# A change to a kernel

A Trainium2 kernel in raw Bass. Each change is traced through the code before it is run; then its result is given, and at the end why.

## The inputs

From the reference program:

~~~python
kernel_name = 'mk_xattn_ffn_d1_seqx_r8_a7a450'
~~~

The reference program's inputs, by name, type and shape:

~~~text
x: float32 [16, 128, 256]
ctx_1024: float32 [16, 128, 128]
L0_xattn_Wq: float32 [256, 2048]
L0_xattn_Wk: float32 [128, 2048]
L0_xattn_Wv: float32 [128, 2048]
L0_xattn_Wo: float32 [2048, 256]
L0_xattn_gq: float32 [128]
L0_xattn_gk: float32 [128]
L0_ffn_w_gate: float32 [1024, 256]
L0_ffn_w_up: float32 [1024, 256]
L0_ffn_w_down: float32 [256, 1024]
L0_ffn_ln_weight: float32 [1024]
~~~

## The kernel

This version passes the check below. Parts that the changes do not touch are left out, as marked.

~~~python
from contextlib import ExitStack
import concourse.bass as bass
from concourse import mybir
from concourse.alu_op_type import AluOpType as ALU
F32 = mybir.dt.float32
F16 = mybir.dt.float16
ACT = mybir.ActivationFunctionType
AX_X = mybir.AxisListType.X
P = 128
B, SQ, DM = 16, 128, 256
SKV, CD = 128, 128
H, D = 16, 128
INNER = H * D
FF = 1024
KT = DM // P
G, HG = 4, 4
GW = HG * D
NT = B * G
FJ = FF // P
ATT_EPS = 1e-5
LN_EPS = 1e-5
Q_EPS = 1e-5
RMS_EPS = 1e-6
TINY = 1e-15
ROUND = 12582912.0
TOP = 4096.0
H_SCALE = 256.0
Q_SHIFT = 2.0 ** -13
SQ_SHIFT = 2.0 ** -21
K_SCALE = 256.0
P_SCALE = 32768.0
O_SHIFT = 2.0 ** -15
TOP_A = 2.0 ** 15
SUM_SHIFT = 2.0 ** -3
AT_SSQ, AT_S, AT_X, AT_O, AT_E = 1, 3, 4, 6, 7
AT_T, AT_GU, AT_HT, AT_DN, AT_FO = 1, 2, 5, 6, 7
FFN_AT = NT + AT_X - AT_GU - 1
F_CHUNKS = 12
FW = 3 * KT * FF // F_CHUNKS
PREP_AT = NT - 2
ROOTS_ON, CENTER_ON = 1, 2
LN_FIRST = (PREP_AT - AT_E - 1) // G
XB = 4
W_CHUNKS = 6
A_AT = {3: (0, 4), 4: (4, 6), 5: (6, 8)}
TOT_AT = 2
SQ_AT = {0: (0, 2), 1: (2, 4), 2: (4, 6)}
STAT_AT = {1: (1, 2), 2: (2, 3), 3: (3, 4)}
ROOT_AT = {1: (1, 2), 3: (2, 4)}
APPLY_AT = {0: (2, 4), 2: (4, 8), 4: (8, 12), 6: (12, 16)}
LN_AT = {'first': (0, 1), 0: (1, 2), 2: (2, 3), 3: (3, 4), 4: (4, 5), 5: (5, 6), 6: (6, 8)}
C_AT = {2: (0, 1), 3: (1, 4)}
ABS_AT = {5: 0, 6: 1, 7: 2}
LN_BANK = (0, 1, 0, 0, 0, 0, 0, 1)
SLOTS = 4
def build_program(nc, xP, ctxP, ctxT, wqP, wk, wvP, woP, gq, gk, wgP, wuP, wdP, lnw, out):
    stack = ExitStack()
    with stack:
        def sb(name, shape, dt=F32):
            return stack.enter_context(nc.sbuf_tensor(name, shape, dt))
        def pb(name, shape, dt=F32):
            return stack.enter_context(nc.psum_tensor(name, shape, dt))
        def sem(name):
            return stack.enter_context(nc.semaphore(name))
# ... lines 65 to 85 left out
        qhl = sb("qhl", [P, 4, 2, GW], F16)
        phl = sb("phl", [P, 2, 2, GW], F16)
        pT = sb("pT", [P, 2, 2, GW], F16)
        ohl = sb("ohl", [P, 2, 2, GW], F16)
# ... lines 90 to 110 left out
        epsk = sb("epsk", [P, 2])
        mulq = sb("mulq", [P, 1])
        osc = sb("osc", [P, 1])
        tmp = sb("tmp", [P, 8])
        kjunk = sb("kjunk", [P, GW], F16)
        kss = sb("kss", [P, 2, HG])
        kqe = sb("kqe", [P, 2, 2 * HG])
        rkq = sb("rkq", [P, 4, 2 * HG])
        qsq = work[:, 2 * GW:4 * GW].rearrange("p (s n) -> p s n", s=2)
        smax_sb = sb("smax", [P, 2, HG])
        nbias = sb("nbias", [P, 2, HG])
        pe = work[:, 4 * GW:6 * GW].rearrange("p (s n) -> p s n", s=2)
        pn = work[:, 6 * GW:8 * GW].rearrange("p (s n) -> p s n", s=2)
        psm = sb("psm", [P, 2, HG])
        rinv = sb("rinv", [P, 2, HG])
        pss = sb("pss", [P, 2, HG])
        hf = work[:, 0:XB * DM].rearrange("p (s n) -> p s n", s=XB)
        junk0 = work[:, 6 * GW:8 * GW].bitcast(F16)
        junk1 = wvo[:, 0:2 * GW].bitcast(F16)
        def hf_of(b):
            return hf[:, b % XB, :]
        KQ = pb("KQ", [P, 2 * GW])
        SO = pb("SO", [P, 2 * GW])
        QB = KQ[:, GW:2 * GW]
        SB, OB = SO[:, 0:GW], SO[:, GW:2 * GW]
        TK = pb("TK", [P, 2 * GW], F16)
        EB = pb("EB", [P, 512])
        TM = pb("TM", [P, 2 * GW])
        TPf, MB = TM[:, 0:GW], TM[:, GW:2 * GW]
        TKf = TK[:, :].bitcast(F32)
        KB = (KQ[:, 0:GW], TKf)
        c_psum = TPf[:, 16:16 + 2 * HG].rearrange("p (s h) -> p s h", s=2)
        smax_ps = TPf[:, 0:2 * HG].rearrange("p (s h) -> p s h", s=2)
        def smax_of(b, s):
            return smax_sb[:, s, :] if isinstance(b, int) and b < 2 else smax_ps[:, s, :]
        A_banks = (OB, EB[:, :])
        LN_banks = (TPf, EB[:, :], OB, SB)
# ... lines 148 to 189 left out
        khi_ok = sem("khi_ok")
        klo_ok = sem("klo_ok")
        kT_in = [sem(f"kT_in{i}") for i in range(2)]
        root_ok = sem("root_ok")
        q_ps = sem("q_ps")
        qhi_ok = sem("qhi_ok")
        qlo_ok = sem("qlo_ok")
        qsq_ok = sem("qsq_ok")
        ssq_ps = sem("ssq_ps")
        qse_ok = sem("qse_ok")
        s_ps = sem("s_ps")
        smax_ok = sem("smax_ok")
        nb_ok = sem("nb_ok")
        exp_ok = sem("exp_ok")
        rinv_ok = sem("rinv_ok")
        pss_ok = sem("pss_ok")
        pn_ok = sem("pn_ok")
        phi_ok = sem("phi_ok")
        plo_ok = sem("plo_ok")
        pT_in = [sem(f"pT_in{i}") for i in range(2)]
        o_ps = sem("o_ps")
        ohi_ok = sem("ohi_ok")
        olo_ok = sem("olo_ok")
        e_ps = sem("e_ps")
        x1_ok = sem("x1_ok")
        absum = sb("absum", [P, 3])
        wmean = sb("wmean", [P, 3])
        cst_ok = sem("cst_ok")
        winv = sb("winv", [P, F_CHUNKS])
        wm127 = sb("wm127", [P, 3])
        rmse = sb("rmse", [P, 1])
# ... lines 221 to 237 left out
        def slots(ap, n):
            return ap.rearrange("p (s n) -> p s n", s=n)
# ... lines 240 to 285 left out
        def straight(step, lo, hi):
            for s in range(lo, hi):
                step(s // G, s % G)
        def steps(eng, fill, early, step, drain, ffn):
            straight(fill, 0, G)
            straight(early, G, 2 * G)
            with eng.Fori(2, 2 + F_CHUNKS) as b:
                for g in range(G):
                    step(b, g)
            straight(drain, G * (2 + F_CHUNKS), FFN_AT)
            for s in range(2 * G):
                if FFN_AT + s < NT + AT_E + 1:
                    drain((FFN_AT + s) // G, (FFN_AT + s) % G)
                ffn(s // G, s % G)
            with eng.Fori(2, B // G) as b:
# ... lines 301 to 303 left out
        def live(b, g, off, n=NT):
            return not isinstance(b, int) or 0 <= G * b + g - off < n
        def now(b, g):
            return G * b + g if isinstance(b, int) else -1
        def batch(b, g, off):
            return b + (g - off) // G
        def need(eng, s, b, g, off, back=0):
            k = g - off + 1 - back
            if isinstance(b, int):
                if G * b + k > 0:
                    eng.wait_ge(s, G * b + k)
            else:
                eng.wait_ge(s, b * G + k)
        def need_dma(eng, s, b, g, off, back=0):
            k = g - off - back
            if isinstance(b, int):
                if G * b + k >= 0:
                    eng.wait_ge(s, 16 * ((G * b + k) // 2 + 1))
            else:
                eng.wait_ge(s, b * (8 * G) + 16 * (k // 2 + 1))
        def pairs(matmul, out, left, right, start, stop):
            for n, (i, j) in enumerate(((0, 0), (0, 1), (1, 0))):
                last = matmul(out, lhsT=left(i), rhs=right(j), start=start and n == 0, stop=stop and n == 2)
            return last
        def heads(ap):
            return ap.rearrange("p (h n) -> p h n", h=HG)
        def spread(ap, n):
            return ap.rearrange("p (h a) -> p h a", a=1).to_broadcast([P, HG, n])
        def part(n, c):
            return lambda i: (wks[:, i, c] if n == "k" else wqs[:, i, :, c])
        def group_cols(g):
            return slice(g * GW, (g + 1) * GW)
        def c_cols(g):
            return lambda i: cTs[:, i, group_cols(g)]
        def k_split(g):
            return part("k", group_cols(g)), wk_f[:, group_cols(g)], 5 if g else 2
        def q_split(g):
            return part("q", group_cols(g)), wq_f[:, g, :, :], 4 if g else 0
        splits = [q_split(0), (c_cols(0), cT_f[:, group_cols(0)], 1), k_split(0)]
        for g in range(1, G):
# ... lines 344 to 346 left out
        HI_AT = {'start': (0, 3), 1: (3, 9), 2: (9, 11), 4: (11, 12)}
        LO_AT = {'start': (0, 1, 2), 0: (3, 4, 5, 6, 7), 1: (8,), 5: (9, 10), 6: (11,)}
        W_SPLIT, CT_SPLIT = 9, 12
        ln_parts = (slice(0, LN_FIRST), slice(LN_FIRST, B))
        @block.sync
        def _(sp):
            def x_load(i):
                c = slice(XB * i, XB * i + XB)
                sp.dma_start(xs[:, c, :], xP[:, c, :]).then_inc(x_in[i], 16)
# ... lines 356 to 367 left out
            def k_transpose(t):
                if 1 <= t <= NT:
                    k = t - 1
                    sp.wait_ge(klo_ok, k + 1)
                    if k >= 2:
                        sp.wait_ge(s_ps, k - 1)
                    sp.dma_start_transpose(kT[:, k % 2, :, :].rearrange("p a (h n) -> p (a h) n", h=HG),
                                           khl[:, k % 2, :, :].rearrange("p a n -> p (a n)")).then_inc(kT_in[k % 2], 16)
            for t in range(NT + 4):
# ... lines 377 to 387 left out
                if t >= 4:
# ... lines 389 to 392 left out
                    sp.dma_start_transpose(pT[:, k % 2, :, :].rearrange("p a (h n) -> p (a h) n", h=HG),
                                           phl[:, k % 2, :, :].rearrange("p a n -> p (a n)")).then_inc(pT_in[k % 2], 16)
                if t < NT - 1:
                    k_transpose(t)
# ... lines 397 to 402 left out
        def _(pool):
# ... lines 404 to 417 left out
            def roots(lo, hi):
                pool.wait_ge(stats, hi)
                c = slice(XB * lo, XB * hi)
                pool.tensor_tensor(rstd[:, c], rstd[:, c], negh[:, c], ALU.pow).then_inc(rstd_ok, 1)
            roots(0, 1)
            def c_low(i):
                c = slice(XB * i, XB * i + XB)
                pool.wait_ge(c_hi, i + 1)
                pool.tensor_tensor(cs[:, 1, c, :], c_f[:, c, :], cs[:, 0, c, :], ALU.subtract).then_inc(c_lo, 1)
            def ffn_roots(i):
                c = ln_parts[i]
                pool.wait_ge(f_va, i + 1)
                pool.tensor_tensor(fvar[:, c], fvar[:, c], negh[:, c], ALU.pow).then_inc(f_rs, 1)
            def ffn_roots_first(b, g):
                if now(b, g) == PREP_AT + ROOTS_ON:
                    ffn_roots(0)
            def roots_at(b, g):
                if now(b, g) in ROOT_AT:
                    roots(*ROOT_AT[now(b, g)])
            def A_root(b, g):
                if now(b, g) == TOT_AT:
                    pool.wait_ge(totA_ok, 1)
                    pool.tensor_tensor(nrmA[:, :], nrmA[:, :], negh[:, 0:2], ALU.pow).then_inc(nrmA_ok, 1)
            def p_scaled(b, g):
                if live(b, g, AT_X):
                    s = (g - AT_X) % 2
                    need(pool, rinv_ok, b, g, AT_X)
                    need(pool, plo_ok, b, g, AT_X, 2)
                    pool.tensor_tensor(heads(pn[:, s, :]), heads(pe[:, s, :]), spread(rinv[:, s, :], SKV),
                                       ALU.mult).then_inc(pn_ok, 1)
            def kq_roots(b, g):
                if live(b, g, 0, NT + 1):
                    if live(b, g, 0):
                        need(pool, kse_ok, b, g, 0)
                    need(pool, qse_ok, b, g, 1)
                    need(pool, klo_ok, b, g, 0, 4)
                    need(pool, exp_ok, b, g, 0, 5)
                    pool.tensor_tensor(rkq[:, g % 4, :], kqe[:, g % 2, :], negh[:, 0:2 * HG],
                                       ALU.pow).then_inc(root_ok, 1)
            def c_lows(b, g):
                for i in range(*C_AT.get(now(b, g), (0, 0))):
                    c_low(i)
            def p_low(b, g):
                if live(b, g, AT_X):
                    s = (g - AT_X) % 2
                    need(pool, phi_ok, b, g, AT_X)
                    need_dma(pool, pT_in[s], b, g, AT_X, 2)
                    pool.tensor_tensor(phl[:, s, 1, :], pn[:, s, :], phl[:, s, 0, :],
                                       ALU.subtract).then_inc(plo_ok, 1)
            def fill(b, g):
                A_root(b, g)
                c_lows(b, g)
                roots_at(b, g)
                kq_roots(b, g)
            def early(b, g):
                c_lows(b, g)
                roots_at(b, g)
                p_scaled(b, g)
                p_low(b, g)
                A_root(b, g)
                kq_roots(b, g)
            def step(b, g):
                p_scaled(b, g)
                kq_roots(b, g)
                p_low(b, g)
            def drain(b, g):
                ffn_roots_first(b, g)
                p_scaled(b, g)
                kq_roots(b, g)
                p_low(b, g)
            def ffn(b, g):
# ... lines 489 to 493 left out
                if live(b, g, 3, B):
# ... lines 495 to 503 left out
                    pool.tensor_tensor(hrr[:, r, :], hva[:, r, :], negh[:, 0:1],
                                       ALU.pow).then_inc(f_rr, 1)
                if now(b, g) == G + 2:
                    ffn_roots(1)
# ... lines 508 to 520 left out
        def _(act):
# ... lines 522 to 524 left out
            def copy_scaled(o, i, s):
                return act.activation(o, i, ACT.Copy, scale=s)
            def ln_high(at):
                for i in range(*LN_AT.get(at, (0, 0))):
                    act.wait_ge(hT_ps, i + 1)
                    act.copy(hT[:, 0, :, 2 * i * SQ:(2 * i + 2) * SQ],
                             LN_banks[LN_BANK[i]].rearrange("p (k n) -> p k n", k=KT)).then_inc(hhi_ok, 1)
            def absolutes(i, s, src, o):
                act.wait_ge(s, 16)
                act.wait_ge(asum_ok, i)
                act.activation(junk0[:, 0:src.shape[1]], src, ACT.Abs, scale=SUM_SHIFT, accum_out=o).then_inc(asum_ok, 1)
# ... lines 536 to 539 left out
            def split(at):
                for dst, src, n in splits[slice(*HI_AT.get(at, (0, 0)))]:
                    if n > 3:
                        act.wait_ge(scl_ok, 2)
                    copy_scaled(dst(0), src, scl[:, n:n + 1]).then_inc(w_hi, 1)
            split("start")
            absolutes(2, wk_in[1], wk_f[:, GW:INNER], amax2[:, 1:2])
            def c_high(i):
                c = slice(XB * i, XB * i + XB)
                act.wait_ge(c_in, 16)
                copy_scaled(cs[:, 0, c, :], c_f[:, c, :], scl[:, 1:2])
                copy_scaled(c_f[:, c, :], c_f[:, c, :], scl[:, 1:2]).then_inc(c_hi, 1)
            def A_out(at):
                for i in range(*A_AT.get(at, (0, 0))):
                    act.wait_ge(A_ps, i + 1)
                    act.wait_ge(Ascl_ok, 1)
                    copy_scaled(As[:, 0, 2 * i:2 * i + 2, :], A_banks[i % 2].rearrange("p (h n) -> p h n", h=2),
                                sclA[:, 0:1]).then_inc(A_hi, 1)
            def ln_highs(b, g):
                if now(b, g) > 0:
                    ln_high(now(b, g) - 1)
            def c_highs(b, g):
                for i in range(*C_AT.get(now(b, g), (0, 0))):
                    c_high(i)
            def ffn_round(b, g):
                if not isinstance(b, int) and g == 0:
                    c = bass.ds((b - 2) * FW, FW)
                    act.wait_ge(wscl_ok, 1)
                    act.activation(stage[:, c], stage[:, c], ACT.Identity,
                                   scale=winv[:, bass.ds(b - 2, 1)], bias=roundc[:, 0:1]).then_inc(wr_ok, 1)
            def exponentials(b, g):
                if live(b, g, AT_X):
                    s = (g - AT_X) % 2
                    need(act, nb_ok, b, g, AT_X)
                    need(act, pn_ok, b, g, AT_X, 2)
                    for h in range(HG):
                        c = slice(h * SKV, (h + 1) * SKV)
                        ins = act.activation(pe[:, s, c], SB[:, c], ACT.Exp,
                                             scale=rkq[:, (g - AT_X + 1) % 4, HG + h:HG + h + 1],
                                             bias=nbias[:, s, h:h + 1], accum_out=psm[:, s, h:h + 1])
                    ins.then_inc(exp_ok, 1)
            def splits_at(b, g):
                split(now(b, g))
            def ffn_absolutes(b, g):
                if now(b, g) in ABS_AT:
                    i = ABS_AT[now(b, g)]
                    act.wait_ge(ffn_in, 48)
                    act.wait_ge(A_ps, H // 2)
                    act.wait_ge(wsum_ok, i)
                    act.activation(junk1, stage[:, i * 2048:(i + 1) * 2048], ACT.Abs,
                                   accum_out=absum[:, i:i + 1]).then_inc(wsum_ok, 1)
            def q_pieces(b, g):
                if live(b, g, 0):
                    s = g % 2
                    need(act, q_ps, b, g, 0)
                    need(act, ssq_ps, b, g, 0, 2)
                    act.activation(qsq[:, s, :], QB, ACT.Square, scale=SQ_SHIFT).then_inc(qsq_ok, 1)
                    need(act, s_ps, b, g, 0, 4)
                    if now(b, g) == 0:
                        act.wait_ge(scales_ok, 1)
                    copy_scaled(qhl[:, g, 0, :], QB, gcol[:, 0:1]).then_inc(qhi_ok, 1)
            def k_squares(b, g):
                if live(b, g, 0):
                    s = g % 2
                    need(act, k_ps, b, g, 0)
                    need(act, kse_ok, b, g, 0, 2)
                    need(act, ksq_ok, b, g, 0, 1)
                    for h in range(HG):
                        c = slice(h * D, (h + 1) * D)
                        ins = act.activation(kjunk[:, c], KB[s][:, c], ACT.Square, accum_out=kss[:, s, h:h + 1])
                    ins.then_inc(ksq_ok, 1)
            def A_outs(b, g):
                A_out(now(b, g))
            def o_high(b, g):
                if live(b, g, AT_O):
                    s = (g - AT_O) % 2
                    need(act, o_ps, b, g, AT_O)
                    need(act, e_ps, b, g, AT_O, 2)
                    act.activation(ohl[:, s, 0, :], OB, ACT.Copy, scale=O_SHIFT).then_inc(ohi_ok, 1)
            def fill(b, g):
                ffn_absolutes(b, g)
                splits_at(b, g)
                c_highs(b, g)
                q_pieces(b, g)
                ln_highs(b, g)
                k_squares(b, g)
                A_outs(b, g)
            def early(b, g):
                ln_highs(b, g)
                splits_at(b, g)
                exponentials(b, g)
                q_pieces(b, g)
                A_outs(b, g)
                ffn_absolutes(b, g)
                k_squares(b, g)
                c_highs(b, g)
                o_high(b, g)
            def step(b, g):
                ffn_round(b, g)
                exponentials(b, g)
                q_pieces(b, g)
                k_squares(b, g)
                o_high(b, g)
            def drain(b, g):
                exponentials(b, g)
                q_pieces(b, g)
                k_squares(b, g)
                o_high(b, g)
            def ffn(b, g):
                if now(b, g) == 0:
                    act.wait_ge(f_nm, 1)
                    act.wait_ge(q_ps, NT)
                if live(b, g, AT_HT + 1, B):
                    s = (g - AT_HT - 1) % 2
                    if now(b, g) == AT_HT + 1:
                        act.wait_ge(plo_ok, NT)
                    need(act, f_hT_ps, b, g, AT_HT + 1)
                    need(act, f_y, b, g, AT_HT + 1, 2)
                    act.activation(hqT[:, s, :, :], SO[:, :].rearrange("p (j n) -> p j n", j=FJ), ACT.Identity,
# ... lines 659 to 670 left out
                if live(b, g, 1, B):
# ... lines 672 to 674 left out
                    act.activation(fxr[:, s, :], fx[:, s, :], ACT.Identity, scale=xsc[:, r, :],
                                   bias=roundc[:, 0:1]).then_inc(f_xr, 1)
                if live(b, g, AT_GU, B):
                    r = (g - AT_GU) % SLOTS
                    s = (g - AT_GU) % 2
                    if now(b, g) == AT_GU + 1:
                        act.wait_ge(plo_ok, NT)
                    need(act, f_g, b, g, AT_GU)
                    need(act, f_hh, b, g, AT_GU, 2)
                    need(act, f_cg, b, g, AT_GU)
                    act.activation(sil[s], KQ[:, :], ACT.Silu, scale=xcg[:, r, 0:1]).then_inc(f_sil, 1)
                if live(b, g, AT_T, B):
# ... lines 687 to 695 left out
        def _(dve):
            count = [0]
            def link(ins):
                count[0] += 1
                ins.then_inc(chain, 1)
                dve.wait_ge(chain, count[0])
            def statistics(i):
                c = slice(XB * i, XB * i + XB)
                dve.wait_ge(x_in[i], 16)
                for b in range(c.start, c.stop):
                    ins = dve.bn_stats(st6[:, b, :], xs[:, b, :])
                link(ins)
                for b in range(c.start, c.stop):
                    ins = dve.bn_aggr(mv[:, b, :], st6[:, b, :])
                link(ins)
                dve.tensor_scalar(rstd[:, c], mv[:, c, 1], LN_EPS, H_SCALE ** -2, ALU.add,
                                  ALU.mult).then_inc(stats, 1)
            def layernorm(lo, hi):
                for b in range(lo, hi):
                    dve.wait_ge(rstd_ok, min(b // XB, 2) + 1)
                    if b >= XB:
                        dve.wait_ge(hT_ps, b // 2 - 1)
                    dve.tensor_scalar(hf_of(b), xs[:, b, :], mv[:, b, 0:1], rstd[:, b:b + 1],
                                      ALU.subtract, ALU.mult).then_inc(h_ok, 1)
            def amax_of(n, src):
                return dve.tensor_reduce(amax[:, n:n + 1], src, axis=AX_X, op=ALU.max, apply_absolute_value=True)
            def ln_low(lo, hi):
                for i in range(lo, hi):
                    dve.wait_ge(hhi_ok, i + 1)
                    c = slice(2 * i * SQ, (2 * i + 2) * SQ)
                    dve.tensor_tensor(hT[:, 1, :, c], LN_banks[LN_BANK[i]].rearrange("p (k n) -> p k n", k=KT),
                                      hT[:, 0, :, c], ALU.subtract).then_inc(hlo_ok, 1)
            def weight_max(g):
                dve.wait_ge(wq_in[g], 16)
                return dve.tensor_reduce(wmax[:, g:g + 1], wq_f[:, g, :, :].rearrange("p k n -> p (k n)"), axis=AX_X,
                                         op=ALU.max, apply_absolute_value=True)
            def eps_k(i, c):
                link(dve.tensor_scalar(epsk[:, i:i + 1], scl[:, 1:2], scl[:, c:c + 1], None, ALU.mult))
            def eps_k2(i):
                return dve.tensor_scalar(epsk[:, i:i + 1], epsk[:, i:i + 1], epsk[:, i:i + 1], D * Q_EPS, ALU.mult, ALU.mult)
            def eps_q(i, c):
                dve.tensor_scalar(epsq[:, i:i + 1], scl[:, c:c + 1], scl[:, c:c + 1], Q_EPS * 2.0 ** -19, ALU.mult, ALU.mult)
            def maxima(n, bank):
                link(dve.tensor_reduce(gmax[0:n, :], bank, axis=AX_X, op=ALU.max))
                dve.tensor_scalar(gdiag[0:n, 0:n], ident_f[0:n, 0:n], gmax[0:n, 0:1], None, ALU.mult).then_inc(gdiag_ok, 1)
            statistics(0)
            dve.wait_ge(g_in, 32)
# ... lines 743 to 749 left out
            dve.wait_ge(gmax_ps, 1)
            link(dve.tensor_scalar(tmp[:, 0:4], MB[:, 4:8], TINY, None, ALU.max))
            link(dve.reciprocal(tmp[:, 4:8], tmp[:, 0:4]))
            dve.tensor_scalar(scl[:, 0:4], tmp[:, 4:8], TOP, None, ALU.mult).then_inc(scl_ok, 1)
            dve.wait_ge(scl_ok, 1)
            eps_k(0, 2)
# ... lines 756 to 760 left out
            def split(at):
                for i in LO_AT.get(at, ()):
                    dst, src, n = splits[i]
                    dve.wait_ge(w_hi, i + 1)
                    dve.scalar_tensor_tensor(out=dst(1), in0=src, scalar=scl[:, n:n + 1], in1=dst(0),
                                             op0=ALU.mult, op1=ALU.subtract).then_inc(w_lo, 1)
# ... lines 767 to 773 left out
            dve.wait_ge(gmax_ps, 2)
            link(dve.tensor_scalar(tmp2[:, 0:2], MB[:, 8:10], TINY, None, ALU.max))
            link(dve.reciprocal(tmp2[:, 2:4], tmp2[:, 0:2]))
            dve.tensor_scalar(scl[:, 4:6], tmp2[:, 2:4], TOP, None, ALU.mult).then_inc(scl_ok, 1)
            dve.wait_ge(scl_ok, 2)
            eps_k(1, 5)
            eps_q(1, 4)
            link(eps_k2(1))
            def A_low(at):
                for i in range(*A_AT.get(at, (0, 0))):
                    dve.wait_ge(A_hi, i + 1)
                    dve.scalar_tensor_tensor(out=As[:, 1, 2 * i:2 * i + 2, :],
                                             in0=A_banks[i % 2].rearrange("p (h n) -> p h n", h=2),
                                             scalar=sclA[:, 0:1], in1=As[:, 0, 2 * i:2 * i + 2, :],
                                             op0=ALU.mult, op1=ALU.subtract).then_inc(A_lo, 1)
            def center(i):
                c = ln_parts[i]
                dve.wait_ge(f_rs, i + 1)
                dve.scalar_tensor_tensor(out=fnm[:, c], in0=mv[:, c, 0], scalar=-1.0, in1=fvar[:, c],
                                         op0=ALU.mult, op1=ALU.mult).then_inc(f_nm, 1)
            def variances(c):
                dve.wait_ge(f_st, c.stop)
                for t in range(c.start, c.stop):
                    ins = dve.bn_aggr(mv[:, t, :], st6[:, t, :])
                link(ins)
                dve.tensor_scalar(fvar[:, c], mv[:, c, 1], LN_EPS, None, ALU.add).then_inc(f_va, 1)
            def ln_lows(b, g):
                if now(b, g) > 0:
                    ln_low(*LN_AT.get(now(b, g) - 1, (0, 0)))
            def x1_stats(b, g):
                if (g - AT_E - 1) % G == G - 1 and live(b, g, AT_E + 1):
                    bb = batch(b, g, AT_E + 1)
                    dve.wait_ge(x1_ok, bb + 1)
                    dve.bn_stats(st6[:, bb, :], xs[:, bb, :]).then_inc(f_st, 1)
            def p_sums(b, g):
                if live(b, g, AT_X):
                    s = (g - AT_X) % 2
                    need(dve, exp_ok, b, g, AT_X)
                    need(dve, pn_ok, b, g, AT_X, 2)
                    if isinstance(b, int) and (b < 2 or now(b, g) >= FFN_AT + AT_GU):
                        dve.tensor_scalar(pss[:, s, :], psm[:, s, :], 1.0 / P_SCALE, None,
                                          ALU.mult).then_inc(pss_ok, 1)
                    else:
                        dve.tensor_tensor(pss[:, s, :], psm[:, s, :], c_psum[:, 0, :], ALU.mult).then_inc(pss_ok, 1)
            def layernorms(b, g):
                if now(b, g) in APPLY_AT:
                    layernorm(*APPLY_AT[now(b, g)])
            def q_norm(b, g):
                if live(b, g, AT_SSQ):
                    need(dve, ssq_ps, b, g, AT_SSQ)
                    need(dve, root_ok, b, g, AT_SSQ, 1)
                    e = min((g - AT_SSQ) % G, 1)
                    dve.tensor_scalar(kqe[:, g % 2, HG:2 * HG], MB[:, 0:HG], epsq[:, e:e + 1], mulq[:, 0:1],
                                      ALU.add, ALU.mult).then_inc(qse_ok, 1)
            def psum_consts(b, g):
                if now(b, g) == 7:
                    dve.wait_ge(hlo_ok, B // 2 - 1)
                    dve.memset(c_psum[:, 0, :], 1.0 / P_SCALE).then_inc(cst_ok, 1)
                    dve.memset(c_psum[:, 1, :], 2.0 ** -23).then_inc(cst_ok, 1)
                    dve.wait_ge(cst_ok, 2)
            def k_high(b, g):
                if live(b, g, 1):
                    s, r = (g - 1) % 2, (g - 1) % 4
                    need(dve, root_ok, b, g, 1)
                    need_dma(dve, kT_in[s], b, g, 1, 2)
                    dve.tensor_tensor(heads(khl[:, s, 0, :]), heads(KB[s]), spread(rkq[:, r, 0:HG], D),
                                      ALU.mult).then_inc(khi_ok, 1)
            def p_reciprocal(b, g):
                if live(b, g, AT_X):
                    s = (g - AT_X) % 2
                    need(dve, pss_ok, b, g, AT_X)
                    dve.reciprocal(rinv[:, s, :], pss[:, s, :]).then_inc(rinv_ok, 1)
            def center_first(b, g):
                if now(b, g) == PREP_AT + CENTER_ON:
                    center(0)
            def statistics_at(b, g):
                for i in range(*STAT_AT.get(now(b, g), (0, 0))):
                    statistics(i)
            def row_max(b, g):
                if live(b, g, AT_S):
                    s = (g - AT_S) % 2
                    need(dve, s_ps, b, g, AT_S)
                    dve.tensor_reduce(smax_of(b, s), heads(SB), axis=AX_X, op=ALU.max).then_inc(smax_ok, 1)
            def ffn_scales(b, g):
                if now(b, g) == 7:
                    dve.wait_ge(wgs_ok, 1)
                    dve.wait_ge(c_lo, B // XB)
                    link(dve.tensor_scalar(wmean[:, :], MB[:, 8:11], 1.0 / (DM * FF), 1e-5, ALU.mult, ALU.max))
                    dve.tensor_scalar(wm127[:, 0:2], wmean[:, 0:2], 1.0, None, ALU.mult)
                    dve.tensor_scalar(wm127[:, 2:3], wmean[:, 2:3], 1.0 / 127, None, ALU.mult).then_inc(wm_ok, 1)
                    n = F_CHUNKS // 3
                    dve.reciprocal(winv[:, :].rearrange("p (w n) -> p w n", n=n),
                                   wmean[:, :].rearrange("p (w a) -> p w a", a=1).to_broadcast([P, 3, n])
                                   ).then_inc(wscl_ok, 1)
            def q_low(b, g):
                if live(b, g, 0):
                    s = g % 2
                    need(dve, qhi_ok, b, g, 0)
                    dve.scalar_tensor_tensor(out=qhl[:, g, 1, :], in0=QB, scalar=gcol[:, 0:1],
                                             in1=qhl[:, g, 0, :], op0=ALU.mult,
                                             op1=ALU.subtract).then_inc(qlo_ok, 1)
            def k_norm(b, g):
                if live(b, g, 0):
                    s = g % 2
                    need(dve, ksq_ok, b, g, 0)
                    need(dve, root_ok, b, g, 0, 2)
                    if isinstance(b, int) and b < 2:
                        dve.tensor_scalar(kqe[:, s, 0:HG], kss[:, s, :], epsk[:, min(g, 1):min(g, 1) + 1], 2.0 ** -23,
                                          ALU.add, ALU.mult).then_inc(kse_ok, 1)
                    else:
                        dve.scalar_tensor_tensor(out=kqe[:, s, 0:HG], in0=kss[:, s, :],
                                                 scalar=epsk[:, min(g, 1):min(g, 1) + 1],
                                                 in1=c_psum[:, 1, :], op0=ALU.add, op1=ALU.mult).then_inc(kse_ok, 1)
            def biases(b, g):
                if live(b, g, AT_S):
                    s, r = (g - AT_S) % 2, (g - AT_S + 1) % 4
                    need(dve, smax_ok, b, g, AT_S)
                    need(dve, root_ok, b, g, AT_S, -1)
                    need(dve, exp_ok, b, g, AT_S, 2)
                    dve.scalar_tensor_tensor(out=nbias[:, s, :], in0=smax_of(b, s), scalar=-1.0,
                                             in1=rkq[:, r, HG:2 * HG], op0=ALU.mult, op1=ALU.mult).then_inc(nb_ok, 1)
            def splits_at(b, g):
                split(now(b, g))
            def gram_trace(b, g):
                if now(b, g) == TOT_AT:
                    dve.wait_ge(gram_ps, 6)
                    diag = SB[:, 2 * P:4 * P].rearrange("p (s n) -> p s n", s=2)
                    dve.tensor_tensor(diag, SB[:, 0:2 * P].rearrange("p (s n) -> p s n", s=2),
                                      ident_f[:, :].rearrange("p (a n) -> p a n", a=1).to_broadcast([P, 2, P]),
                                      ALU.mult).then_inc(gram_ok, 1)
                    dve.wait_ge(gram_ok, 1)
                    dve.tensor_reduce(ssA[:, :], diag, axis=AX_X, op=ALU.add).then_inc(sumA_ok, 1)
            def A_total_in(b, g):
                if now(b, g) == TOT_AT:
                    dve.wait_ge(totA_ps, 1)
                    dve.tensor_scalar(nrmA[:, :], MB[:, 4:6], TINY ** 2, None, ALU.max).then_inc(totA_ok, 1)
            def A_scale(b, g):
                if now(b, g) == TOT_AT:
                    dve.wait_ge(nrmA_ok, 1)
                    link(dve.tensor_scalar(sclA[:, :], nrmA[:, 0:1], nrmA[:, 1:2], TOP_A, ALU.mult, ALU.mult))
                    link(dve.tensor_scalar(osc[:, :], scl[:, 1:2], sclA[:, :], P_SCALE * O_SHIFT,
                                           ALU.mult, ALU.mult))
                    dve.reciprocal(osc[:, :], osc[:, :]).then_inc(Ascl_ok, 1)
            def variances_first(b, g):
                if now(b, g) == PREP_AT:
                    variances(ln_parts[0])
            def A_lows(b, g):
                A_low(now(b, g))
            def k_low(b, g):
                if live(b, g, 1):
                    s, r = (g - 1) % 2, (g - 1) % 4
                    need(dve, khi_ok, b, g, 1)
                    for h in range(HG):
                        c = slice(h * D, (h + 1) * D)
                        ins = dve.scalar_tensor_tensor(out=khl[:, s, 1, c], in0=KB[s][:, c],
                                                       scalar=rkq[:, r, h:h + 1], in1=khl[:, s, 0, c],
                                                       op0=ALU.mult, op1=ALU.subtract)
                    ins.then_inc(klo_ok, 1)
            def ffn_ternary(b, g):
                if not isinstance(b, int) and g == 3:
                    c = bass.ds((b - 2) * FW, FW)
                    dve.wait_ge(wcl_ok, b - 1)
                    dve.tensor_scalar(tern[:, c], stage[:, c], 1.0, None, ALU.min).then_inc(wc_ok, 1)
            def ffn_clamp(b, g):
                if not isinstance(b, int) and g == 2:
                    c = bass.ds((b - 2) * FW, FW)
                    dve.wait_ge(wr_ok, b - 1)
                    dve.tensor_scalar(stage[:, c], stage[:, c], -ROUND, -1.0, ALU.add, ALU.max).then_inc(wcl_ok, 1)
            def residual(b, g):
                if (g - AT_E) % G == G - 1 and live(b, g, AT_E):
                    bb = batch(b, g, AT_E)
                    need(dve, e_ps, b, g, AT_E)
                    dve.scalar_tensor_tensor(out=xs[:, bb, :], in0=EB[:, 0:DM], scalar=osc[:, 0:1],
                                             in1=xs[:, bb, :], op0=ALU.mult, op1=ALU.add).then_inc(x1_ok, 1)
            def p_high(b, g):
                if live(b, g, AT_X):
                    s = (g - AT_X) % 2
                    need(dve, pn_ok, b, g, AT_X)
                    need_dma(dve, pT_in[s], b, g, AT_X, 2)
                    dve.tensor_copy(phl[:, s, 0, :], pn[:, s, :]).then_inc(phi_ok, 1)
            def o_low(b, g):
                if live(b, g, AT_O):
                    s = (g - AT_O) % 2
                    need(dve, ohi_ok, b, g, AT_O)
                    dve.scalar_tensor_tensor(out=ohl[:, s, 1, :], in0=OB, scalar=O_SHIFT,
                                             in1=ohl[:, s, 0, :], op0=ALU.mult,
                                             op1=ALU.subtract).then_inc(olo_ok, 1)
# ... lines 961 to 965 left out
                row_max(b, g)
                A_lows(b, g)
                q_norm(b, g)
                gram_trace(b, g)
                biases(b, g)
                k_high(b, g)
                k_norm(b, g)
                A_total_in(b, g)
                k_low(b, g)
                A_scale(b, g)
                splits_at(b, g)
            def early(b, g):
                q_norm(b, g)
                x1_stats(b, g)
                A_total_in(b, g)
                p_sums(b, g)
                layernorms(b, g)
                p_reciprocal(b, g)
                A_scale(b, g)
                splits_at(b, g)
                ln_lows(b, g)
                statistics_at(b, g)
                q_low(b, g)
                row_max(b, g)
                psum_consts(b, g)
                biases(b, g)
                k_high(b, g)
                A_lows(b, g)
                residual(b, g)
                ffn_scales(b, g)
                p_high(b, g)
                k_norm(b, g)
                o_low(b, g)
                k_low(b, g)
                gram_trace(b, g)
            def step(b, g):
                x1_stats(b, g)
                p_sums(b, g)
                q_norm(b, g)
                k_high(b, g)
                p_reciprocal(b, g)
                row_max(b, g)
                q_low(b, g)
                k_norm(b, g)
                biases(b, g)
                k_low(b, g)
                ffn_ternary(b, g)
                ffn_clamp(b, g)
                residual(b, g)
                p_high(b, g)
                o_low(b, g)
            def drain(b, g):
                x1_stats(b, g)
                p_sums(b, g)
                q_norm(b, g)
                k_high(b, g)
                p_reciprocal(b, g)
                center_first(b, g)
                row_max(b, g)
                q_low(b, g)
                k_norm(b, g)
                biases(b, g)
                variances_first(b, g)
                k_low(b, g)
                residual(b, g)
                p_high(b, g)
                o_low(b, g)
            def ffn(b, g):
                if live(b, g, 4, B):
                    s, r = (g - 4) % 2, (g - 4) % SLOTS
                    need(dve, f_hw, b, g, 4)
                    dve.tensor_reduce(ham[:, r, :], hw[:, s, :], axis=AX_X, op=ALU.max,
                                      apply_absolute_value=True).then_inc(f_hm, 1)
                if live(b, g, AT_FO, B):
                    s, r, t = (g - AT_FO) % 2, (g - AT_FO) % SLOTS, b * G + g - AT_FO
                    need(dve, f_y, b, g, AT_FO)
                    need(dve, f_cd, b, g, AT_FO)
                    if not isinstance(b, int) or t >= 2:
                        dve.wait_ge(stored[s], (t - s) * 8)
                    dve.scalar_tensor_tensor(out=fo[:, s, :], in0=EB[:, 0:DM], scalar=hcd[:, r, :],
# ... lines 1046 to 1060 left out
                if live(b, g, 4, B):
                    r = (g - 4) % SLOTS
                    need(dve, f_hc, b, g, 4)
                    dve.reciprocal(hin[:, r, :], hcl[:, r, :]).then_inc(f_hi, 1)
                if live(b, g, 0, B):
                    r = g % SLOTS
# ... lines 1067 to 1082 left out
                if live(b, g, 0, B):
                    r = g % SLOTS
                    need(dve, f_xc, b, g, 0)
                    need(dve, f_xr, b, g, 0, 4)
                    dve.reciprocal(xsc[:, r, :], xcl[:, r, :]).then_inc(f_sx, 1)
                if live(b, g, AT_GU, B):
                    s, r = (g - AT_GU) % 2, (g - AT_GU) % SLOTS
                    need(dve, f_sil, b, g, AT_GU)
                    need(dve, f_gu, b, g, AT_GU)
                    need(dve, f_sq, b, g, AT_GU, 2)
                    need(dve, f_hw, b, g, AT_GU, 2)
                    dve.scalar_tensor_tensor(out=hh[:, s, :], in0=TM[:, :], scalar=xcg[:, r, 1:2], in1=sil[s],
                                             op0=ALU.mult, op1=ALU.mult).then_inc(f_hh, 1)
            steps(dve, fill, early, step, drain, ffn)
        @block.tensor
        def _(te):
            def wvo_product(i):
                for j in range(2):
                    ins = te.matmul(A_banks[i % 2][:, j * DM:(j + 1) * DM], lhsT=wvT_f[:, 2 * i + j, :],
                                    rhs=wo_f[:, 2 * i + j, :], start=True, stop=True)
                ins.then_inc(A_ps, 1)
            def grams(at):
                for i in range(*SQ_AT.get(at, (0, 0))):
                    te.wait_ge(wvo_in[0 if i >= 2 else 1], 16)
                    m = slice(0, CD) if i < 2 else slice(P * (i % 2), P * (i % 2) + P)
                    src, lo = (wvT_f, 8 * i) if i < 2 else (wo_f, 8 * (i // 2 - 1))
                    o = SB[:, 0:P] if i < 2 else SB[:, P:2 * P]
                    for h in range(lo, lo + 8):
                        ins = te.matmul(o, lhsT=src[:, h, m], rhs=src[:, h, m],
                                        start=h == 0 and i in (0, 2), stop=h == H - 1 and i in (1, 5))
                    ins.then_inc(gram_ps, 1)
            te.wait_ge(consts, 9)
# ... lines 1115 to 1151 left out
            def second_maxima(b, g):
                if now(b, g) == 0:
                    te.wait_ge(amax2_ok, 1)
                    te.wait_ge(asum_ok, 3)
                    te.transpose(MB[0:2, P:2 * P], amax2[:, :], ident_f[:, :]).then_inc(gT_ps, 1)
                    te.wait_ge(gdiag_ok, 2)
                    te.matmul(MB[:, 8:10], lhsT=ones_f[0:2, :], rhs=gdiag[0:2, 0:2], start=True,
                              stop=True).then_inc(gmax_ps, 1)
            def A_products(b, g):
                for i in range(*A_AT.get(now(b, g), (0, 0))):
                    if i == 0:
                        te.wait_ge(hlo_ok, 2)
                    if i >= 2:
                        te.wait_ge(A_lo, i - 1)
                    wvo_product(i)
# ... lines 1167 to 1181 left out
            def k_product(b, g):
                if live(b, g, 0):
                    tok = bass.ds(b * SKV, SKV)
                    need(te, klo_ok, b, g, 0, 2)
                    if now(b, g) == 0:
                        te.wait_ge(w_lo, 3)
                    if now(b, g) in range(1, G):
                        te.wait_ge(w_lo, 3 + 2 * g)
                    pairs(te.matmul, KB[g % 2], lambda i: cTs[:, i, tok],
                          lambda j: wks[:, j, g * GW:(g + 1) * GW], True, True).then_inc(k_ps, 1)
# ... lines 1192 to 1204 left out
            def ffn_sums(b, g):
                if now(b, g) == 2 * G - 1:
                    te.wait_ge(wsum_ok, 3)
                    te.wait_ge(qse_ok, 2 * G - 1)
                    te.matmul(MB[:, 8:11], lhsT=ones_f[:, :], rhs=absum[:, :], start=True, stop=True).then_inc(wgs_ok, 1)
            def output(b, g):
                if live(b, g, AT_O):
                    s, bb = (g - AT_O) % 2, batch(b, g, AT_O)
                    if now(b, g) == AT_O:
                        te.wait_ge(c_lo, 1)
                        te.wait_ge(A_lo, H // 2)
                    if now(b, g) == 2 * G - 1:
                        te.wait_ge(c_lo, B // XB)
                    need_dma(te, pT_in[s], b, g, AT_O)
                    need(te, olo_ok, b, g, AT_O, 1)
                    pairs(te.matmul, OB, lambda i: cs[:, i, bb, :], lambda j: pT[:, s, j, :],
                          True, True).then_inc(o_ps, 1)
            def ln_transposed(b, g):
                ln_transposes(now(b, g) if now(b, g) >= 0 else None)
            def grams_at(b, g):
                grams(now(b, g))
            def A_total(b, g):
                if now(b, g) == TOT_AT:
                    te.wait_ge(sumA_ok, 1)
                    te.wait_ge(qse_ok, TOT_AT)
                    te.matmul(MB[:, 4:6], lhsT=ones_f[:, :], rhs=ssA[:, :], start=True, stop=True).then_inc(totA_ps, 1)
                    for s in wvo_in:
                        te.wait_ge(s, 16)
# ... lines 1233 to 1248 left out
            def fill(b, g):
                q_product(b, g)
                scores(b, g)
                second_maxima(b, g)
                q_sums(b, g)
                k_product(b, g)
                A_products(b, g)
                grams_at(b, g)
                A_total(b, g)
                ln_transposed(b, g)
# ... lines 1259 to 1271 left out
            def step(b, g):
                q_product(b, g)
                q_sums(b, g)
                k_product(b, g)
                scores(b, g)
                output(b, g)
                e_product(b, g)
            def drain(b, g):
                q_product(b, g)
                q_sums(b, g)
                k_product(b, g)
                scores(b, g)
                output(b, g)
                e_product(b, g)
            def ffn_product(banks, w, s):
                for i in range(2):
                    for k in range(KT):
                        ins = te.matmul(banks[:, i * 512:(i + 1) * 512], lhsT=fxT[:, s, k, :],
                                        rhs=w[:, k, i * 512:(i + 1) * 512], start=k == 0, stop=k == KT - 1)
                return ins
# ... lines 1292 to 1337 left out
_OUT = (B, SQ, DM)
def kernel(x, ctx_1024, L0_xattn_Wq, L0_xattn_Wk, L0_xattn_Wv, L0_xattn_Wo, L0_xattn_gq, L0_xattn_gk,
# ... lines 1340 to 1361 left out
    args = [nc.dram_tensor(k, v.shape, mybir.dt.from_np(v.dtype), kind="ExternalInput").ap()
            for k, v in arrays.items()]
    args.append(nc.dram_tensor("out_0", _OUT, F32, kind="ExternalOutput").ap())
# ... lines 1365 to 1368 left out
~~~

## The check

Each version is built for the chip and then run in the instruction-level simulator with its race detector on. The run must end, and the outputs must be finite and agree with the reference within bounds. A version can fail by a data race, a semaphore race, a deadlock, NaN or inf, wrong values, a read of memory that it has not written, or a refusal by the build. The simulator fills memory that was never written with NaN and refuses most reads of bytes that still belong to an earlier tile.

## Change 1, to the kernel above

~~~diff
--- before.py
+++ after.py
@@ -123,7 +123,6 @@
         pn = work[:, 6 * GW:8 * GW].rearrange("p (s n) -> p s n", s=2)
         psm = sb("psm", [P, 2, HG])
         rinv = sb("rinv", [P, 2, HG])
-        pss = sb("pss", [P, 2, HG])
         hf = work[:, 0:XB * DM].rearrange("p (s n) -> p s n", s=XB)
         junk0 = work[:, 6 * GW:8 * GW].bitcast(F16)
         junk1 = wvo[:, 0:2 * GW].bitcast(F16)
@@ -202,7 +201,6 @@
         nb_ok = sem("nb_ok")
         exp_ok = sem("exp_ok")
         rinv_ok = sem("rinv_ok")
-        pss_ok = sem("pss_ok")
         pn_ok = sem("pn_ok")
         phi_ok = sem("phi_ok")
         plo_ok = sem("plo_ok")
@@ -441,6 +439,10 @@
             def p_scaled(b, g):
                 if live(b, g, AT_X):
                     s = (g - AT_X) % 2
+                    need(pool, exp_ok, b, g, AT_X)
+                    need(pool, pn_ok, b, g, AT_X, 2)
+                    pool.tensor_scalar(rinv[:, s, :], psm[:, s, :], -1.0, P_SCALE,
+                                       ALU.pow, ALU.mult).then_inc(rinv_ok, 1)
                     need(pool, rinv_ok, b, g, AT_X)
                     need(pool, plo_ok, b, g, AT_X, 2)
                     pool.tensor_tensor(heads(pn[:, s, :]), heads(pe[:, s, :]), spread(rinv[:, s, :], SKV),
@@ -805,16 +807,6 @@
                     bb = batch(b, g, AT_E + 1)
                     dve.wait_ge(x1_ok, bb + 1)
                     dve.bn_stats(st6[:, bb, :], xs[:, bb, :]).then_inc(f_st, 1)
-            def p_sums(b, g):
-                if live(b, g, AT_X):
-                    s = (g - AT_X) % 2
-                    need(dve, exp_ok, b, g, AT_X)
-                    need(dve, pn_ok, b, g, AT_X, 2)
-                    if isinstance(b, int) and (b < 2 or now(b, g) >= FFN_AT + AT_GU):
-                        dve.tensor_scalar(pss[:, s, :], psm[:, s, :], 1.0 / P_SCALE, None,
-                                          ALU.mult).then_inc(pss_ok, 1)
-                    else:
-                        dve.tensor_tensor(pss[:, s, :], psm[:, s, :], c_psum[:, 0, :], ALU.mult).then_inc(pss_ok, 1)
             def layernorms(b, g):
                 if now(b, g) in APPLY_AT:
                     layernorm(*APPLY_AT[now(b, g)])
@@ -838,11 +830,6 @@
                     need_dma(dve, kT_in[s], b, g, 1, 2)
                     dve.tensor_tensor(heads(khl[:, s, 0, :]), heads(KB[s]), spread(rkq[:, r, 0:HG], D),
                                       ALU.mult).then_inc(khi_ok, 1)
-            def p_reciprocal(b, g):
-                if live(b, g, AT_X):
-                    s = (g - AT_X) % 2
-                    need(dve, pss_ok, b, g, AT_X)
-                    dve.reciprocal(rinv[:, s, :], pss[:, s, :]).then_inc(rinv_ok, 1)
             def center_first(b, g):
                 if now(b, g) == PREP_AT + CENTER_ON:
                     center(0)
@@ -978,9 +965,7 @@
                 q_norm(b, g)
                 x1_stats(b, g)
                 A_total_in(b, g)
-                p_sums(b, g)
                 layernorms(b, g)
-                p_reciprocal(b, g)
                 A_scale(b, g)
                 splits_at(b, g)
                 ln_lows(b, g)
@@ -1000,10 +985,8 @@
                 gram_trace(b, g)
             def step(b, g):
                 x1_stats(b, g)
-                p_sums(b, g)
                 q_norm(b, g)
                 k_high(b, g)
-                p_reciprocal(b, g)
                 row_max(b, g)
                 q_low(b, g)
                 k_norm(b, g)
@@ -1016,10 +999,8 @@
                 o_low(b, g)
             def drain(b, g):
                 x1_stats(b, g)
-                p_sums(b, g)
                 q_norm(b, g)
                 k_high(b, g)
-                p_reciprocal(b, g)
                 center_first(b, g)
                 row_max(b, g)
                 q_low(b, g)
~~~

### Trace

1. Hunks in order.
 - `pss` [128,2,4] fp32 is removed.
 - Semaphore `pss_ok` is removed.
 - Pool `p_scaled` gains waits on `exp_ok` and `pn_ok`, and a `tensor_scalar` from `psm` to `rinv` with `pow -1`, `mult P_SCALE`, incrementing `rinv_ok`.
 - DVE `p_sums` is removed (waits `exp_ok`, `pn_ok`; reads `psm`, and `c_psum[:, 0, :]` in TPf).
 - DVE `p_reciprocal` is removed (wait `pss_ok`; writes `rinv`, incremented `rinv_ok`).
 - Their calls leave DVE `early`, `step` and `drain`.

2. Arithmetic. Before, `pss = psm / 32768` and `rinv = 1 / pss`. Now `rinv = psm ** -1 * 32768`, the same number up to rounding. Base and exponent order: the kernel's `tensor_tensor(rstd, rstd, negh, ALU.pow)` takes in0 as the base, so here `psm` is the base and -1.0 the exponent. `psm` sums 128 exponentials whose bias is minus the row maximum times the scale, so the largest term is about 1 and the sum lies in about 1 to 128. Neither zero nor a negative base arises. The result is 256 to 32768, as before.

3. Operand legality. Pool cannot access PSUM (the Trainium skill, PSUM page). `psm = sb("psm", ...)` and `rinv = sb("rinv", ...)` are both SBUF fp32 with [128,4] views. The removed `c_psum` factor, which would have been illegal on Pool, was not carried over; both scalars are immediates. `ALU.pow` already runs on Pool in `kq_roots`. The two-scalar, two-op form is the one DVE uses. The Trainium skill does not say whether Pool's tensor_scalar takes pow; no printed line contradicts it.

4. Is `psm` written before Pool reads it? Let t = G*b+g and idx = t-4. At t=4 (b=1,g=0), `need(pool, exp_ok, b, g, AT_X)` gives k = 0-4+1 = -3, so it waits for 4-3 = 1. `exponentials` increments once, on the fourth head's instruction; ScalarE is strict FIFO, and the increment comes after all four `accum_out` writes. In the loop at b=2, g=0 the value is 8-3 = 5, idx 4. At b=7, g=2 (t=30) it is 28-1 = 27, idx 26. At t=67 it is 64, the last idx 63. Each read has its writer.

5. Can ACT overwrite `psm[:, s]` while Pool reads it? For idx k, ACT waits `need(act, pn_ok, b, g, AT_X, 2)`, value k-1, meaning pn of idx k-2 has completed. That Pool instruction was issued after the wait on `rinv_ok` k-1, which comes from completion of the `psm` reader. At t=6, idx 2, slot 0: `pn_ok >= 1` implies the idx 0 read has finished. Ordered at every trip.

6. `rinv` inside Pool. Consecutive Pool instructions may overlap across cores, but the code puts `need(pool, rinv_ok, b, g, AT_X)` between writer and reader: value 1 at t=4, 5 at t=8, 64 at t=67. The rewrite of a slot waits `need(pool, pn_ok, b, g, AT_X, 2)`: at t=6 k = 2-4+1-2 = -3, value 1, so idx 0's reader is done before slot 0 is rewritten. At t=4 and 5 the value is not positive, no wait is issued, and the slots are fresh.

7. Is `rinv_ok` ambiguous? Its only printed incrementer is now the new instruction, once per idx, and the same engine waits for each value. Each increment has a wait before the next. `exp_ok` was already waited on by Pool in `kq_roots`, so that use adds no second incrementer.

8. Could Pool wait for itself or close a cycle? At t=4, `p_scaled` needs exp idx 0, which needs `nb_ok` 1 from `biases` at t=3. That needs `root_ok` value 3-3+1+1 = 2, produced by Pool at t=0 and 1. In the steady loop, exp idx t-4 needs the biases of step t-1 and roots up to index t-3, all earlier on Pool. ACT's `pn_ok` wait there concerns idx t-6, also earlier. The old path went through the same exp before DVE; the new path is shorter. No cycle appears in the printed queues.

9. Waits that DVE lost: `exp_ok` for idx t-4, `pn_ok` for idx t-6, and `pss_ok`. Who relied on them?
 - `biases` rewriting `nbias`: own wait `exp_ok` value t-4, covering idx t-5, the slot's previous user.
 - `row_max` rewriting the smax slot of idx t-5: read by DVE's own `biases` at t-2; `p_high` at t-1 waited for pn of idx t-5, which follows exp and hence `nb_ok` of that idx.
 - `q_norm` writing `kqe`: own wait `root_ok` t-1, covering index t-2. `k_norm` has the same.
 - `k_high` on `khl`: `need_dma(dve, kT_in[s], ...)` stands.
 - `q_low`: `qhi_ok` stands.
 - `p_high` keeps `pn_ok` idx t-4 and `pT_in`; this is stronger than both lost waits, and precedes `ffn` in every overlapped step.
 Only operations between the old `p_sums` and `p_high` could be exposed, and those listed are closed individually.

10. Early steps: `layernorms` at t=4 and 6 follows the removed `p_sums` call. It writes `hf` = work columns 0 to 1023; `pe` starts at 2048 and `pn` at 3072, so there is no overlap with Pool or ACT slots. Its waits on `rstd_ok` and `hT_ps` remain. `psum_consts` keeps `hlo_ok >= 7`.

11. Does Pool's write of `pn` still follow the old `junk0` writes on the same bytes (`absolutes`)? Pool now waits `exp_ok` directly, and ACT issued those instructions before exp idx 0 on its FIFO queue. Closed directly rather than through DVE.

12. PSUM. The removed read of TPf takes away a DVE access and adds none. `c_psum[:, 0, :]` is still memset and is merely unused; `c_psum[:, 1, :]` is still read by `k_norm`. For SB, `row_max` still waits on `s_ps`. The tensor queue's scores and the FFN waits before writing SB or TM are left out; the smax reads in TPf at t=66 precede the FFN product at t=67 on unseen lines. No printed wait that would order them was removed.

13. Names: printed lines after the change hold no remaining `pss` or `pss_ok`. Left-out lines cannot be checked. Space shrinks by 32 bytes per partition, and one semaphore is freed.

14. Weighing: no fault was found. The riskiest access is Pool's new read of `psm` against ACT's rewrite, closed by `need(act, pn_ok, b, g, AT_X, 2)` together with Pool's `need(pool, rinv_ok, ...)`. The residual risk is refusal of pow in Pool's tensor_scalar or an unseen dependence. The forecast is that the version passes.

Verdict before the run: it passes the check (chance of passing: 86 in 100).

### Result

The version was refused by the build.

~~~text
AssertionError: tensor_scalar on nc.gpsimd: op0=pow and op1=mult must each be one of bypass, add, subtract, mult, max, min, is_equal, is_gt, is_ge, is_le, is_lt, the Pool engine's TENSOR_SCALAR op set (neuron-cc: NCC_IXCG966 "Instruction engine check failed (Pool)"; a bit-vector op pair is a Vector-engine-only form there, NCC_IBIR766). not_equal and the bit-vector ops run on nc.vector.tensor_scalar; divide, pow, mod and abs_max on neither engine's tensor_scalar
  line 289, in steps: straight(early, G, 2 * G)
  line 286, in straight: step(s // G, s % G)
  line 477, in early: p_scaled(b, g)
  line 444, in p_scaled: pool.tensor_scalar(rinv[:, s, :], psm[:, s, :], -1.0, P_SCALE,
~~~

## Trying a fix

The message refuses the new `pool.tensor_scalar(rinv[:, s, :], psm[:, s, :], -1.0, P_SCALE, ALU.pow, ALU.mult)` in `p_scaled`, first reached from `early`: op0=pow is outside Pool's TENSOR_SCALAR set, while op1=mult is inside it. Step 14 of the trace named this refusal only as residual risk, and step 3 took the form as legal because `kq_roots` uses `ALU.pow`; that call is a `tensor_tensor`, whose exponent is a tensor. The message adds that pow runs on neither engine's `tensor_scalar`, so moving the line to DVE would not cure it. The repair has to supply an exponent tensor of -1.0, a `tensor_tensor` pow, and a separate multiplication by `P_SCALE`, with a Pool wait between each writer and reader. Doing this on Pool keeps the chain off DVE and `pss` gone. No other printed `tensor_scalar` uses pow.

~~~diff
--- before.py
+++ after.py
@@ -124,4 +124,5 @@
         psm = sb("psm", [P, 2, HG])
         rinv = sb("rinv", [P, 2, HG])
+        negp = sb("negp", [P, HG])
         hf = work[:, 0:XB * DM].rearrange("p (s n) -> p s n", s=XB)
         junk0 = work[:, 6 * GW:8 * GW].bitcast(F16)
@@ -202,4 +203,5 @@
         exp_ok = sem("exp_ok")
         rinv_ok = sem("rinv_ok")
+        pss_ok = sem("pss_ok")
         pn_ok = sem("pn_ok")
         phi_ok = sem("phi_ok")
@@ -419,4 +421,5 @@
                 pool.tensor_tensor(rstd[:, c], rstd[:, c], negh[:, c], ALU.pow).then_inc(rstd_ok, 1)
             roots(0, 1)
+            pool.memset(negp[:, :], -1.0).then_inc(pss_ok, 1)
             def c_low(i):
                 c = slice(XB * i, XB * i + XB)
@@ -442,6 +445,10 @@
                     need(pool, exp_ok, b, g, AT_X)
                     need(pool, pn_ok, b, g, AT_X, 2)
-                    pool.tensor_scalar(rinv[:, s, :], psm[:, s, :], -1.0, P_SCALE,
-                                       ALU.pow, ALU.mult).then_inc(rinv_ok, 1)
+                    if now(b, g) == AT_X:
+                        pool.wait_ge(pss_ok, 1)
+                    pool.tensor_tensor(rinv[:, s, :], psm[:, s, :], negp[:, :], ALU.pow).then_inc(pss_ok, 1)
+                    need(pool, pss_ok, b, g, AT_X, -1)
+                    pool.tensor_scalar(rinv[:, s, :], rinv[:, s, :], P_SCALE, None,
+                                       ALU.mult).then_inc(rinv_ok, 1)
                     need(pool, rinv_ok, b, g, AT_X)
                     need(pool, plo_ok, b, g, AT_X, 2)
~~~

Pow now takes the accepted `tensor_tensor` form and Pool's `tensor_scalar` only multiplies. The memset makes `pss_ok` 1 and the pow of index k makes it k + 2, which `need` with back -1 awaits: 2 at t=4, 65 at t=67. `rinv_ok` still counts one per index. `negp` takes half the bytes that `pss` had, and the semaphore total returns to its old count. A dependence of left-out FFN lines on the lost DVE waits is the main risk. Chance of passing: 83 in 100.

The patched version passed the check.

The pass confirms that the build accepts the split form and that its order and values hold in the simulator; no run was made on a chip. The patch cures the fault with Pool forming the reciprocal. It gives up the single instruction and the removal of `pss_ok`. The words "The repair has to supply an exponent tensor" before the patch are too strong: the kernel before the change formed the inverse with `dve.reciprocal` and passed, so the exponent tensor is only one way, which keeps the work on Pool. The forecast's risk about left-out FFN lines was a guess.

## Why change 1 failed

The deciding rule is the build's own: an ALU op is accepted per instruction and engine, so an op open to Pool's `tensor_tensor` can be closed to its `tensor_scalar`. The op set of Pool's `tensor_scalar` comes from the tool message; that its `tensor_tensor` takes pow is shown by the kernel and the patched version, which both passed.

Before the change no `tensor_scalar` here needed a power. DVE's `p_sums` only multiplied `psm`, and the inverse came from `dve.reciprocal(rinv[:, s, :], pss[:, s, :])`, an instruction of its own.

On a chip. The build refuses this version, so no program exists and nothing reaches a chip.

The trace in hindsight. Step 3 went wrong. It said "`ALU.pow` already runs on Pool in `kq_roots`" and "The two-scalar, two-op form is the one DVE uses", then joined the two as if an op legal in one instruction were legal in another. It also treated the lack of a contradicting line as enough, and step 14 kept the doubt only as a residual risk.

The printed code held a warning. In the kernel before the change, every printed pow is a `pool.tensor_tensor` with a slice of `negh` as exponent. Every printed two-op `tensor_scalar` uses add, subtract, mult or max. That pattern does not prove the rule, but it shows that the new form had no precedent in passing code.

The version with change 1 alone was never built, so its ordering was not run. The patched version keeps the waits on `exp_ok` and `pn_ok` that steps 4 to 6 rest on, and it passed with DVE's removed waits still absent, which agrees with step 9.

To carry over. When a change uses an ALU op in an instruction or on an engine where the passing code does not have it, check the op against the set of that instruction on that engine; here pow passes in Pool's `tensor_tensor` and is refused in its `tensor_scalar`.
